# A change to a kernel

A Trainium2 kernel in raw Bass. Each change is traced through the code before it is run; then its result is given, and at the end why.

## The inputs

From the reference program:

~~~python
kernel_name = 'mk_sandwich_d2_jaxref_r8_72d48a'
~~~

The reference program's inputs, by name, type and shape:

~~~text
L0_attn_x: float32 [8, 512, 128]
L0_attn_ln1_w: float32 [6, 128]
L0_attn_ln1_b: float32 [6, 128]
L0_attn_wq: float32 [6, 128, 128]
L0_attn_wk: float32 [6, 128, 128]
L0_attn_wv: float32 [6, 128, 128]
L0_attn_wo: float32 [6, 128, 128]
L0_attn_bo: float32 [6, 128]
L0_attn_ln2_w: float32 [6, 128]
L0_attn_ln2_b: float32 [6, 128]
L0_attn_w1: float32 [6, 128, 512]
L0_attn_w2: float32 [6, 512, 128]
L0_ffn_W_fc: float32 [512, 128]
L0_ffn_W_proj: float32 [128, 512]
L1_attn_Win: float32 [128, 128]
L1_attn_bin_: float32 [128]
L1_attn_A_log: float32 [128, 64]
L1_attn_B: float32 [128, 64]
L1_attn_C: float32 [128, 64]
L1_attn_Dp: float32 [128]
L1_attn_dt: float32 [128]
L1_attn_Wout: float32 [128, 128]
L1_attn_bout: float32 [128]
L1_ffn_W_r: float32 [128, 128]
L1_ffn_W_k: float32 [128, 128]
L1_ffn_W_v: float32 [128, 128]
L1_ffn_mu_r: float32 [128]
L1_ffn_mu_k: float32 [128]
~~~

## The kernel

This version passes the check below. Parts that the changes do not touch are left out, as marked.

~~~python
import numpy as np
import concourse.bass as bass
from concourse import mybir
from contextlib import ExitStack
FP32 = mybir.dt.float32
F32R = mybir.dt.float32r
BF16 = mybir.dt.bfloat16
ALU = mybir.AluOpType
ACT = mybir.ActivationFunctionType
AX = mybir.AxisListType
P = 128
BATCH = 8
SEQ = 512
TILES = SEQ // P
LAYERS = 6
HEADS = 8
DH = P // HEADS
FB = 4
STATES = 64
BINS = 2 * SEQ // P
GROUP = 4
PAIRS = P // 2
EPS = 1e-5
LEAK = 0.01
BETA = 0.9
STEPS = 5
ITEMS = LAYERS * BATCH
def some(value):
    return not isinstance(value, int) or value > 0
def alone(eng, passed, value):
    if not isinstance(value, int):
        eng.sem_inc(passed, 1)
SHARED = [
# ... lines 34 to 64 left out
def seq(t, b):
    return t[:, bass.ds(b * SEQ, SEQ)]
def tile(t, b, j):
    return t[:, bass.ds(b * SEQ + j * P, P)]
# ... lines 69 to 96 left out
    last = (LAYERS - 1) % 2
# ... lines 98 to 100 left out
def live(n):
    if not isinstance(n, int):
        return True, True, True
    return n < ITEMS, 1 <= n <= ITEMS, 2 <= n <= ITEMS + 1
# ... lines 105 to 128 left out
def build(nc, x, qkv, wo, w1, w2, lnc, bo, fcT, proj, winT, woutT, alog, bmat, cmat, dtr, dp, bins_,
          bouts, wrT, wkT, wvT, mu, ident, cent, hmask, iota, fwd, fwdx, inv, out):
    ctx = ExitStack()
    with ctx:
        def sb(name, shape, dt=FP32):
            return ctx.enter_context(nc.sbuf_tensor(name, [P, *shape] if len(shape) == 1 else shape, dt))
        def sem(name):
            return ctx.enter_context(nc.semaphore(name))
        X = sb("X", [BATCH * SEQ])
        XI = sb("XI", [BATCH * SEQ])
        ID = sb("ID", [P])
        CENT = sb("CENT", [P])
        HMASK = sb("HMASK", [P])
        IOTA = sb("IOTA", [P])
        EIGHTH = sb("EIGHTH", [1, P])
        MHALF = sb("MHALF", [2 * TILES])
        IDB = sb("IDB", [P], BF16)
        QKV = [sb(f"QKV{s}", [3 * P]) for s in range(2)]
        WO = [sb(f"WO{s}", [P]) for s in range(2)]
        W1 = [sb(f"W1{s}", [FB * P]) for s in range(2)]
        W2 = [sb(f"W2{s}", [FB * P]) for s in range(2)]
        LNC = [sb(f"LNC{s}", [4]) for s in range(2)]
        BO = [sb(f"BO{s}", [1, P]) for s in range(2)]
        QKH = [sb(f"QKH{s}", [2 * P], F32R) for s in range(2)]
        QKL = [sb(f"QKL{s}", [2 * P], F32R) for s in range(2)]
        WV = [sb(f"WV{s}", [P]) for s in range(2)]
        W1H = [sb(f"W1H{s}", [FB * P], F32R) for s in range(2)]
        W1L = [sb(f"W1L{s}", [FB * P], F32R) for s in range(2)]
        BIAS = [sb(f"BIAS{s}", [2 + FB]) for s in range(2)]
        BM = [sb(f"BM{s}", [P]) for s in range(2)]
        LNP = [sb(f"LNP{i}", [P]) for i in range(2)]
        MBV = sb("MBV", [P])
        STATS, JOIN, RSTD = sb("STATS", [P, 2 * TILES, 6]), sb("JOIN", [P, 6, 2 * TILES]), sb("RSTD", [2 * TILES])
        ST1, MV1, VE1, R1 = sb("ST1", [24]), sb("MV1", [8]), sb("VE1", [4]), sb("R1", [4])
        ST2, MV2, VE2, R2 = sb("ST2", [24]), sb("MV2", [8]), sb("VE2", [4]), sb("R2", [4])
        XR = sb("XR", [SEQ])
        XTF = sb("XTF", [SEQ])
        XTH, XTL = sb("XTH", [SEQ], F32R), sb("XTL", [SEQ], F32R)
        QF, QB = sb("QF", [SEQ]), sb("QB", [SEQ])
        QMX, QSM, QRC = sb("QMX", [32]), sb("QSM", [32]), sb("QRC", [32])
        QS = sb("QS", [SEQ])
        NKM, KSM, KRC = sb("NKM", [1]), sb("KSM", [1]), sb("KRC", [1])
        EK, EKT = sb("EK", [SEQ]), sb("EKT", [SEQ])
        GT, CT, MM = sb("GT", [P]), sb("CT", [P]), sb("MM", [P])
        NM1, ST3, MV3, VE3, R3, NM3 = sb("NM1", [4]), sb("ST3", [24]), sb("MV3", [8]), sb("VE3", [4]), sb("R3", [4]), sb("NM3", [4])
        ST4, MV4, VE4, R4, NM2 = sb("ST4", [24]), sb("MV4", [8]), sb("VE4", [4]), sb("R4", [4]), sb("NM2", [4])
        STX, MVX = sb("STX", [BATCH * TILES * 6]), sb("MVX", [BATCH * TILES * 2])
        VEX, RX = sb("VEX", [BATCH * TILES]), sb("RX", [BATCH * TILES])
        XR2 = sb("XR2", [SEQ])
        X2H, X2L = sb("X2H", [SEQ], F32R), sb("X2L", [SEQ], F32R)
        HA = [sb(f"HA{i}", [SEQ]) for i in range(2)]
        HL = [sb(f"HL{i}", [SEQ]) for i in range(2)]
        FCT = sb("FCT", [FB * P])
        FCH, FCL = sb("FCH", [FB * P], F32R), sb("FCL", [FB * P], F32R)
        PROJ = sb("PROJ", [FB * P])
        SPK = [sb(f"SPK{i}", [SEQ], BF16) for i in range(STEPS)]
        YM, ACC, MEM = sb("YM", [SEQ]), sb("ACC", [SEQ]), sb("MEM", [SEQ])
        SH = sb("SH", [1 + SEQ])
        FWD = sb("FWD", [TILES * BINS * P])
        FWDX = sb("FWDX", [TILES * 2 * P])
        INV = sb("INV", [BINS * SEQ])
        BIG = sb("BIG", [PAIRS * P])
        E2 = BIG
        UALL = BIG[:, 0:BATCH * SEQ]
        YF = BIG[:, BATCH * SEQ:BATCH * SEQ + BINS * SEQ]
        ALOG, BMAT, CMAT, DTR = (sb(n, [PAIRS]) for n in ("ALOG", "BMAT", "CMAT", "DTR"))
        LA, CDB = sb("LA", [PAIRS]), sb("CDB", [PAIRS])
        E1 = sb("E1", [PAIRS * TILES])
        CE1 = sb("CE1", [PAIRS * 2 * TILES])
        DP = sb("DP", [1, P])
        KTM = sb("KTM", [TILES * P])
        KRE, KIM, KRE2 = sb("KRE", [TILES * P]), sb("KIM", [TILES * P]), sb("KRE2", [P])
        WINT, WOUTT, BIN, BOUT = (sb(n, [P]) for n in ("WINT", "WOUTT", "BIN", "BOUT"))
        WINC = sb("WINC", [P])
        WRT, WKT, WVT, MU = sb("WRT", [P]), sb("WKT", [P]), sb("WVT", [P]), sb("MU", [2])
        PS = [ctx.enter_context(nc.psum_tensor(f"PS{i}", [P, SEQ], FP32)) for i in range(8)]
        pXT, pQ, pK, pX2, pH, pY, pW = PS[0], PS[1], PS[2], PS[3], PS[4:6], PS[6], PS[7]
# ... lines 206 to 220 left out
        at = starts
# ... lines 222 to 267 left out
        W_LOADS = 6 * 16
        SSM_LOADS = 6 * 16
        LATE_LOADS = 13 * 16
        @block.tensor
        def _(pe):
            def mm(o, l, r, start=True, stop=True):
                return nc.tensor.matmul(o, l, r, start=start, stop=stop, skip_group_check=True)
            def split3(o, lh, ll, rh, rl):
                mm(o, ll, rh, True, False)
                mm(o, lh, rl, False, False)
                return mm(o, lh, rh, False, True)
            def transposes(o, i):
                for j in range(TILES):
                    last = nc.tensor.transpose(o[:, j * P:(j + 1) * P], i[:, j * P:(j + 1) * P], ID[:, :])
                return last
            def prepare(l, slot, times, part):
                if part == 0:
                    pe.wait_ge(s["w_in"][slot], times * W_LOADS)
                    pe.wait_ge(s["lnp"], l + 1)
                    if some(l):
                        pe.wait_ge(s["bm_out"], l)
                    mm(pW[:, 0:3 * P], LNP[0][:, :], QKV[slot][:, :]).then_inc(s["wqkv_ps"], 1)
                if part == 1:
                    pe.wait_ge(s["wqkv_out"], 2 * (l + 1))
                    mm(pW[:, :], LNP[1][:, :], W1[slot][:, :]).then_inc(s["w1_ps"], 1)
                if part == 2:
                    pe.wait_ge(s["w1_out"], l + 1)
                    mm(pW[:, 0:1], QKV[slot][:, 0:P], LNC[slot][:, 1:2])
                    mm(pW[:, 1:2], QKV[slot][:, 2 * P:3 * P], LNC[slot][:, 1:2])
                    for f in range(FB):
                        last = mm(pW[:, 2 + f:3 + f], W1[slot][:, f * P:(f + 1) * P], LNC[slot][:, 3:4])
                    last.then_inc(s["bias_ps"], 1)
                if part == 3:
                    pe.wait_ge(s["mbv"], l + 1)
                    mm(pW[:, 0:P], MBV[:, :], WO[slot][:, :], True, False)
                    mm(pW[:, 0:P], EIGHTH[0:1, :], BO[slot][0:1, :], False, True).then_inc(s["bm_ps"], 1)
            pe.wait_ge(s["c_in"], 3 * 16)
            pe.wait_ge(s["eighth"], 1)
            for part in range(4):
                prepare(0, 0, 1, part)
            def step(n, b, slots, following):
# ... lines 309 to 384 left out
            pe.wait_ge(s["bm_out"], LAYERS)
            mm(pW[:, :], CENT[:, :], FCT[:, :]).then_inc(s["fc_ps"], 1)
            pe.wait_ge(s["fc_out"], 1)
            mm(pW[:, 0:P], CENT[:, :], WINT[:, :]).then_inc(s["win_ps"], 1)
            pe.wait_ge(s["win_out"], 1)
            pe.wait_ge(s["ce1"], 1)
            pe.wait_ge(s["e2"], PAIRS // 4)
            for i in range(PAIRS):
                last = mm(pW[:, i * 8:i * 8 + 8], E2[:, i * P:(i + 1) * P], CE1[:, i * 8:i * 8 + 8])
            last.then_inc(s["k_ps"], 1)
            def spectrum(unit):
                part, k = divmod(unit, TILES)
                if unit == 0:
                    pe.wait_ge(s["ktm"], 1)
                elif k == 0:
                    pe.wait_ge(s["kf"], part)
                for j in range(TILES):
                    lhs = FWD[:, j * BINS * P + (part % 2) * SEQ + k * P:][:, 0:P]
                    if part == 1 and k == 0:
                        lhs = FWDX[:, j * 2 * P:j * 2 * P + P]
                    if part == 2:
                        lhs = FWDX[:, j * 2 * P + P:(j + 1) * 2 * P]
                    last = mm(pW[:, k * P:(k + 1) * P], lhs, KTM[:, j * P:(j + 1) * P], j == 0, j == TILES - 1)
                if k == TILES - 1 or part == 2:
                    last.then_inc(s["kf_ps"], 1)
            def spiking(n, live):
                if live(6):
                    i = n - 6
                    pe.wait_ge(s["c_xr"], at["c_xr"] + i + 1)
                    if some(i):
                        pe.wait_ge(s["c_xT"], at["c_xT"] + i)
                    transposes(pXT, QS).then_inc(s["c_xT_ps"], 1)
                if live(2):
                    i = n - 2
                    pe.wait_ge(s["s_xr"], i + 1)
                    if some(i):
                        pe.wait_ge(s["s_lo"], i)
                    transposes(pX2, XR2).then_inc(s["s_xT_ps"], 1)
                    pe.wait_ge(s["s_lo"], i + 1)
                    for f in range(FB):
                        o = slice(f * P, (f + 1) * P)
                        k = i * FB + f
                        if some(k - 1):
                            pe.wait_ge(s["s_relu"], at["s_relu"] + k - 1)
                        split3(pH[f % 2][:, :], FCH[:, o], FCL[:, o], X2H[:, :], X2L[:, :]).then_inc(s["s_h_ps"], 1)
                        if f >= 1:
                            proj_block(i, f - 1)
                    proj_block(i, FB - 1)
                if isinstance(n, int) and 2 <= n <= 5:
                    spectrum(n - 2)
                if isinstance(n, int) and 8 <= n <= 12:
                    spectrum(n - 4)
                if live(6):
                    i = n - 6
                    pe.wait_ge(s["c_xT"], at["c_xT"] + i + 1)
                    if some(i):
                        pe.wait_ge(s["c_u"], i)
                    for j in range(TILES):
                        last = mm(pK[:, j * P:(j + 1) * P], XTF[:, j * P:(j + 1) * P], WINC[:, :])
                    last.then_inc(s["c_u_ps"], 1)
                if live(3):
                    i = n - 3
                    if some(i):
                        pe.wait_ge(s["s_zc"], i)
                    for t in range(STEPS):
                        pe.wait_ge(s["s_spk"], i * STEPS + t + 1)
                        last = mm(pQ[:, :], IDB[:, :], SPK[t][:, :], t == 0, t == STEPS - 1)
                    last.then_inc(s["s_cnt"], 1)
            def proj_block(i, f):
                pe.wait_ge(s["s_sq"], at["s_sq"] + i * FB + f + 1)
                if f == 0:
                    if some(i):
                        pe.wait_ge(s["s_y1"], i)
                for j in range(TILES):
                    last = mm(pY[:, j * P:(j + 1) * P], HL[f % 2][:, j * P:(j + 1) * P],
                              PROJ[:, f * P:(f + 1) * P], f == 0 and j == 0, f == FB - 1)
                last.then_inc(s["s_y_ps"], 1)
# ... lines 462 to 525 left out
        def _(pool):
# ... lines 527 to 530 left out
            def rstd(mv, ve, r, eps, summed, count):
                pool.tensor_scalar(ve[:, :], mv[:, :].rearrange("p (j t) -> p j t", t=2)[:, :, 1], eps, 1.0,
                                   ALU.add, ALU.mult).then_inc(summed, 1)
                pool.wait_ge(summed, count)
                return pool.tensor_tensor(r[:, :], ve[:, :], MHALF[:, 0:TILES], ALU.pow)
# ... lines 536 to 577 left out
            def step(n, b, slots, following):
                has_n, has_p, _ = live(n)
                if has_n:
                    pool.wait_ge(s["xTf"], n + 1)
                    pool.tensor_tensor(XTL[:, :], XTF[:, :], XTH[:, :].bitcast(FP32), ALU.subtract).then_inc(s["xTl"], 1)
                has_next = not isinstance(n, int) or n < ITEMS - 1
                if has_p or has_next:
                    join(0 if has_next else TILES, 2 * TILES if has_p else TILES, n + 1)
                if has_n:
                    pool.wait_ge(s["qmax"], n + 1)
                    pool.tensor_tensor(heads(QB[:, :]), heads(QB[:, :]), QMX[:, :].unsqueeze(2).broadcast_to([P, 32, DH]),
                                       ALU.subtract).then_inc(s["q_sub"], 1)
                if has_next:
                    ln1_power(n + 1)
                if has_n:
                    pool.wait_ge(s["q_rec"], n + 1)
                    pool.tensor_tensor(heads(QB[:, :]), heads(QB[:, :]), QRC[:, :].unsqueeze(2).broadcast_to([P, 32, DH]),
                                       ALU.mult).then_inc(s["q_nrm"], 1)
            layers(pool, step)
            def add_to_x(b, z):
                return pool.tensor_tensor(seq(X, b), seq(X, b), z, ALU.add)
            def spiking(n, live):
                if live(5):
                    i = n - 5
                    pool.wait_ge(s["s_zc"], i + 1)
                    add_to_x(i, EK[:, :]).then_inc(s["s_x2"], 1)
                if live(0):
                    pool.wait_ge(s["s_iv"], at["s_iv"] + n + 1)
                    if some(n):
                        pool.wait_ge(s["s_zi"], n)
                        alone(pool, s["pool_passed"], n)
                    rstd(MV1, VE1, R1, EPS, s["si_ve"], at["si_ve"] + n + 1).then_inc(s["si_r"], 1)
                    mean_rstd(MV1, R1, NM1, s["si_r"], n + 1, s["si_mr"], n + 1).then_inc(s["s_ir"], 1)
                if live(1):
                    i = n - 1
                    pool.wait_ge(s["s_zi"], i + 1)
                    add_to_x(i, XR[:, :]).then_inc(s["s_x1"], 1)
                if live(4):
                    i = n - 4
                    pool.wait_ge(s["s_cv"], i + 1)
                    if some(i):
                        pool.wait_ge(s["s_zc"], i)
                        alone(pool, s["pool_passed"], i)
                    rstd(MV3, VE3, R3, EPS * STEPS * STEPS, s["sc_ve"], i + 1).then_inc(s["sc_r"], 1)
                    mean_rstd(MV3, R3, NM3, s["sc_r"], i + 1, s["sc_mr"], i + 1).then_inc(s["s_cr"], 1)
                if live(5):
                    i = n - 5
                    pool.wait_ge(s["c_xv"], at["c_xv"] + i + 1)
                    if some(i):
                        pool.wait_ge(s["c_xr"], at["c_xr"] + i)
                        alone(pool, s["pool_passed"], i)
                    rstd(MV4, VE4, R4, EPS, s["cx_ve"], at["cx_ve"] + i + 1).then_inc(s["c_rs"], 1)
                if live(1):
                    i = n - 1
                    pool.wait_ge(s["s_xv"], at["s_xv"] + i + 1)
                    if some(i):
                        pool.wait_ge(s["s_xr"], i)
                        alone(pool, s["pool_passed"], i)
                    rstd(MV2, VE2, R2, EPS, s["sx_ve"], at["sx_ve"] + i + 1).then_inc(s["s_xrs"], 1)
            pipeline(pool, 6, spiking)
            def project(item):
                pool.wait_ge(s["c_ov"], at["c_ov"] + item + 1)
                if some(item):
                    pool.wait_ge(s["c_zo"], item)
                rstd(MV3, VE3, R3, EPS, s["co_ve"], at["co_ve"] + item + 1).then_inc(s["co_r"], 1)
                mean_rstd(MV3, R3, NM3, s["co_r"], at["co_r"] + item + 1, s["co_mr"], at["co_mr"] + item + 1).then_inc(s["c_or"], 1)
                pool.wait_ge(s["c_zo"], item + 1)
                add_to_x(item, EK[:, :]).then_inc(s["c_x"], 1)
# ... lines 646 to 663 left out
        def _(act):
            def copy(o, i):
                return nc.scalar.activation(o, i, ACT.Copy)
            def normalise(o, i, r, nm):
                for j in range(TILES):
                    cols = slice(j * P, (j + 1) * P)
                    last = nc.scalar.activation(o[:, cols], i[:, cols] if not callable(i) else i(j), ACT.Identity,
                                                bias=nm[:, j:j + 1], scale=r[:, j:j + 1])
                return last
            def prepare(l, slot, times, part):
                if part == 0:
                    act.wait_ge(s["wqkv_ps"], l + 1)
                    copy(QKH[slot][:, :], pW[:, 0:2 * P]).then_inc(s["wqk_hi"], 1)
                    copy(WV[slot][:, :], pW[:, 2 * P:3 * P]).then_inc(s["wqkv_out"], 1)
                if part == 1:
                    act.wait_ge(s["w1_ps"], l + 1)
                    copy(W1H[slot][:, :], pW[:, :]).then_inc(s["w1_hi"], 1)
                if part == 2:
                    act.wait_ge(s["bias_ps"], l + 1)
                    copy(BIAS[slot][:, :], pW[:, 0:2 + FB]).then_inc(s["bias_out"], 1)
                if part == 3:
                    act.wait_ge(s["bm_ps"], l + 1)
                    copy(BM[slot][:, :], pW[:, 0:P]).then_inc(s["bm_out"], 1)
# ... lines 687 to 690 left out
            for p4 in range(PAIRS // 4):
                act.wait_ge(s["e2_arg"], p4 + 1)
                nc.scalar.activation(E2[:, p4 * 512:(p4 + 1) * 512], E2[:, p4 * 512:(p4 + 1) * 512], ACT.Exp).then_inc(s["e2"], 1)
            for part in range(4):
                prepare(0, 0, 1, part)
            def scaled(o, b, first, src=XI, r=RSTD):
                for j in range(TILES):
                    last = nc.scalar.activation(o[:, j * P:(j + 1) * P], tile(src, b, j), ACT.Copy,
                                                scale=r[:, first + j:first + j + 1])
                return last
            def step(n, b, slots, following):
                has_n, has_p, has_m = live(n)
                has_next = not isinstance(n, int) or n < ITEMS - 1
                wa, wp, wf = slots
                m = n - 2
                k0 = m * FB
                def ha(f):
                    if not has_m:
                        return
                    act.wait_ge(s["h_ps"], k0 + f + 1)
                    if some(k0 + f - 1):
                        act.wait_ge(s["hl"], k0 + f - 1)
                    nc.scalar.activation(HA[f % 2][:, :], pH[f % 2][:, :], ACT.Identity,
                                         bias=BIAS[wf][:, 2 + f:3 + f]).then_inc(s["ha"], 1)
                def part(i):
                    if following is not None:
                        prepare(*following, i)
                ha(0)
                ha(1)
                if has_n:
                    act.wait_ge(s["xT_ps"], n + 1)
                    copy(XTH[:, :], pXT[:, :])
                    copy(XTF[:, :], pXT[:, :]).then_inc(s["xTf"], 1)
                part(0)
                ha(2)
                part(1)
                if has_n:
                    act.wait_ge(s["q_ps"], n + 1)
                    nc.scalar.activation(QF[:, :], pQ[:, :], ACT.Identity, bias=BIAS[wa][:, 0:1]).then_inc(s["q_fm"], 1)
                    act.wait_ge(s["kmax"], n + 1)
                    nc.scalar.activation(EK[:, :], pK[:, :], ACT.Exp, bias=NKM[:, 0:1], accum_out=KSM[:, 0:1]).then_inc(s["ek"], 1)
                ha(3)
                if has_n:
                    act.wait_ge(s["ekT_ps"], n + 1)
                    copy(EKT[:, :], pXT[:, :]).then_inc(s["ek_tm"], 1)
                part(2)
                if has_p:
                    act.wait_ge(s["ln2_rstd"], n)
                    scaled(XR2, before(b, 1), TILES).then_inc(s["xr2"], 1)
                if has_n:
                    act.wait_ge(s["g_ps"], n + 1)
                    copy(GT[:, :], pK[:, 0:P]).then_inc(s["gt"], 1)
                if has_p:
                    act.wait_ge(s["x2T_ps"], n)
                    copy(X2H[:, :], pX2[:, :]).then_inc(s["x2h"], 1)
                if has_n:
                    act.wait_ge(s["q_sub"], n + 1)
                    nc.scalar.activation(QB[:, :], QB[:, :], ACT.Exp).then_inc(s["q_exp"], 1)
                if has_next:
                    act.wait_ge(s["ln1_rstd"], n + 2)
                    scaled(XR, before(b, -1), 0).then_inc(s["xr"], 1)
                part(3)
# ... lines 753 to 755 left out
            act.wait_ge(s["fc_ps"], 1)
            copy(FCH[:, :], pW[:, :]).then_inc(s["fc_hi"], 1)
            act.wait_ge(s["win_ps"], 1)
            copy(WINC[:, :], pW[:, 0:P]).then_inc(s["win_out"], 1)
            def spiking(n, live):
                if live(3):
                    i = n - 3
                    act.wait_ge(s["s_y_ps"], at["s_y_ps"] + (i + 1) * FB)
                    if some(i):
                        act.wait_ge(s["s_acc"], i * (STEPS - 1))
                    copy(YM[:, :], pY[:, :]).then_inc(s["s_y1"], 1)
                if live(2):
                    i = n - 2
                    act.wait_ge(s["s_xrs"], at["s_xrs"] + i + 1)
                    if some(i):
                        act.wait_ge(s["s_xT_ps"], at["s_xT_ps"] + i)
                    scaled(XR2, i, 0, X, R2).then_inc(s["s_xr"], 1)
                if live(6):
                    i = n - 6
                    act.wait_ge(s["c_rs"], at["c_rs"] + i + 1)
                    if some(i):
                        act.wait_ge(s["c_xT_ps"], at["c_xT_ps"] + i)
                    scaled(QS, i, 0, X, R4).then_inc(s["c_xr"], 1)
                if live(2):
                    act.wait_ge(s["s_xT_ps"], at["s_xT_ps"] + n - 2 + 1)
                    copy(X2H[:, :], pX2[:, :]).then_inc(s["s_hi"], 1)
                if live(0):
                    act.wait_ge(s["s_ir"], at["s_ir"] + n + 1)
                    if some(n):
                        act.wait_ge(s["s_x1"], n)
                    normalise(XR[:, :], lambda j: tile(XI, n, j), R1, NM1).then_inc(s["s_zi"], 1)
                if isinstance(n, int) and n == 1:
                    act.wait_ge(s["k_ps"], 1)
                    for h in range(2):
                        last = copy(KTM[:, :].rearrange("p (q h i) -> p h i q", q=TILES, h=2)[:, h],
                                    pW[:, :].rearrange("p (i h q) -> p h i q", h=2, q=TILES)[:, h])
                    last.then_inc(s["k_out"], 1)
                if live(6):
                    i = n - 6
                    act.wait_ge(s["c_xT_ps"], at["c_xT_ps"] + i + 1)
                    if some(i):
                        act.wait_ge(s["c_u_ps"], at["c_u_ps"] + i)
                    copy(XTF[:, :], pXT[:, :]).then_inc(s["c_xT"], 1)
                if live(2):
                    i = n - 2
                    for f in range(FB):
                        k = i * FB + f
                        act.wait_ge(s["s_h_ps"], at["s_h_ps"] + k + 1)
                        nc.scalar.activation(HA[f % 2][:, :], pH[f % 2][:, :], ACT.Relu).then_inc(s["s_relu"], 1)
                        act.wait_ge(s["s_relu"], at["s_relu"] + k + 1)
                        if some(k - 1):
                            act.wait_ge(s["s_y_ps"], at["s_y_ps"] + k - 1)
                        nc.scalar.activation(HL[f % 2][:, :], HA[f % 2][:, :], ACT.Square).then_inc(s["s_sq"], 1)
                if live(4):
                    i = n - 4
                    act.wait_ge(s["s_cr"], i + 1)
                    if some(i):
                        act.wait_ge(s["s_x2"], i)
                    normalise(EK[:, :], pQ[:, :], R3, NM3).then_inc(s["s_zc"], 1)
                for part, (when, o, width) in enumerate(((5, KRE, SEQ), (11, KIM, SEQ), (12, KRE2, P))):
                    if isinstance(n, int) and n == when:
                        act.wait_ge(s["kf_ps"], part + 1)
                        copy(o[:, :], pW[:, 0:width]).then_inc(s["kf"], 1)
            pipeline(act, 6, spiking)
            def inverse(g, i):
# ... lines 821 to 862 left out
        def _(dve):
            tt, ts, stt = nc.vector.tensor_tensor, nc.vector.tensor_scalar, nc.vector.scalar_tensor_tensor
            def stats(src, st, mv, parted, count):
                for j in range(TILES):
                    last = nc.vector.bn_stats(st[:, j * 6:(j + 1) * 6], src(j))
                last.then_inc(parted, 1)
                dve.wait_ge(parted, count)
                alone(dve, s["dve_passed"], count)
                for j in range(TILES):
                    last = nc.vector.bn_aggr(mv[:, 2 * j:2 * j + 2], st[:, j * 6:(j + 1) * 6])
                return last
            nc.vector.memset(EIGHTH[0:1, :], 1.0 / HEADS).then_inc(s["eighth"], 1)
            def prepare(l, slot, times, part):
                if part == 0:
                    dve.wait_ge(s["w_in"][slot], times * W_LOADS)
                    ts(LNP[0][:, :], CENT[:, :], LNC[slot][:, 0:1], None, ALU.mult)
                    ts(LNP[1][:, :], CENT[:, :], LNC[slot][:, 2:3], None, ALU.mult).then_inc(s["lnp"], 1)
                if part == 1:
                    dve.wait_ge(s["wqk_hi"], l + 1)
                    dve.wait_ge(s["wqkv_out"], 2 * l + 1)
                    tt(QKL[slot][:, :], pW[:, 0:2 * P], QKH[slot][:, :].bitcast(FP32), ALU.subtract).then_inc(s["wqkv_out"], 1)
                if part == 2:
                    dve.wait_ge(s["w1_hi"], l + 1)
                    tt(W1L[slot][:, :], pW[:, :], W1H[slot][:, :].bitcast(FP32), ALU.subtract).then_inc(s["w1_out"], 1)
                if part == 3:
                    dve.wait_ge(s["bias_out"], l + 1)
                    ts(MBV[:, :], HMASK[:, :], BIAS[slot][:, 1:2], None, ALU.mult).then_inc(s["mbv"], 1)
                if part == 4:
                    dve.wait_ge(s["bm_out"], l + 1)
                    dve.sem_inc(s["w_ready"], 1)
# ... lines 893 to 917 left out
            nc.vector.tensor_copy(IDB[:, :], ID[:, :])
            nc.vector.memset(SH[:, 0:1], 0.0).then_inc(s["sh0"], 1)
            prepare(0, 0, 1, 0)
            dve.wait_ge(s["x_in"], 16 * BATCH)
            with dve.Fori(0, BATCH) as b:
                for j in range(TILES):
                    last = nc.vector.bn_stats(STX[:, bass.ds(b * (TILES * 6) + j * 6, 6)], tile(X, b, j))
                last.then_inc(s["i_st"], 1)
            dve.wait_ge(s["i_st"], BATCH)
            for b in range(BATCH):
                for j in range(b * TILES, (b + 1) * TILES):
                    last = nc.vector.bn_aggr(MVX[:, 2 * j:2 * j + 2], STX[:, 6 * j:6 * j + 6])
                last.then_inc(s["i_var"], 1)
            for part in range(1, 5):
                prepare(0, 0, 1, part)
            dve.wait_ge(s["i_var"], BATCH)
            for b in range(BATCH):
# ... lines 935 to 945 left out
            def step(n, b, slots, following):
# ... lines 947 to 1022 left out
            dve.wait_ge(s["fc_hi"], 1)
            tt(FCL[:, :], pW[:, :], FCH[:, :].bitcast(FP32), ALU.subtract).then_inc(s["fc_out"], 1)
            def spiking(n, live):
                if isinstance(n, int) and n == 2:
                    dve.wait_ge(s["k_out"], 1)
                    tt(KTM[0:1, 0:P], KTM[0:1, 0:P], DP[0:1, :], ALU.add).then_inc(s["ktm"], 1)
                if live(4):
                    i = n - 4
                    dve.wait_ge(s["s_cnt"], at["s_cnt"] + i + 1)
                    if some(i):
                        dve.wait_ge(s["s_cr"], i)
                        alone(dve, s["dve_passed"], i)
                    stats(lambda j: pQ[:, j * P:(j + 1) * P], ST3, MV3, s["scv_st"], i + 1).then_inc(s["s_cv"], 1)
                if live(0):
                    if some(n):
                        dve.wait_ge(s["s_ir"], at["s_ir"] + n)
                        alone(dve, s["dve_passed"], n)
                    stats(lambda j: tile(XI, n, j), ST1, MV1, s["siv_st"], at["siv_st"] + n + 1).then_inc(s["s_iv"], 1)
                if live(5):
                    i = n - 5
                    dve.wait_ge(s["s_x2"], i + 1)
                    if some(i):
                        dve.wait_ge(s["c_rs"], at["c_rs"] + i)
                    alone(dve, s["dve_passed"], i + 1)
                    stats(lambda j: tile(X, i, j), ST4, MV4, s["cxv_st"], at["cxv_st"] + i + 1).then_inc(s["c_xv"], 1)
                if live(2):
                    i = n - 2
                    dve.wait_ge(s["s_hi"], at["s_hi"] + i + 1)
                    tt(X2L[:, :], pX2[:, :], X2H[:, :].bitcast(FP32), ALU.subtract).then_inc(s["s_lo"], 1)
                if live(1):
                    i = n - 1
                    dve.wait_ge(s["s_x1"], i + 1)
                    if some(i):
                        dve.wait_ge(s["s_xrs"], at["s_xrs"] + i)
                    alone(dve, s["dve_passed"], i + 1)
                    stats(lambda j: tile(X, i, j), ST2, MV2, s["sxv_st"], at["sxv_st"] + i + 1).then_inc(s["s_xv"], 1)
                if live(3):
                    i = n - 3
                    dve.wait_ge(s["s_y1"], i + 1)
                    if some(i):
                        dve.wait_ge(s["s_cnt"], at["s_cnt"] + i)
                    mem = YM
                    for t in range(STEPS):
                        ts(SPK[t][:, :], mem[:, :], 1.0, None, ALU.is_gt).then_inc(s["s_spk"], 1)
                        if t == STEPS - 1:
                            break
                        stt(out=ACC[:, :], in0=mem[:, :], scalar=BETA, in1=YM[:, :], op0=ALU.mult,
                            op1=ALU.add).then_inc(s["s_acc"], 1)
                        dve.wait_ge(s["s_spk"], i * STEPS + t + 1)
                        dve.wait_ge(s["s_acc"], i * (STEPS - 1) + t + 1)
                        mem = MEM
                        tt(MEM[:, :], ACC[:, :], SPK[t][:, :], ALU.subtract).then_inc(s["s_mem"], 1)
                        dve.wait_ge(s["s_mem"], i * (STEPS - 1) + t + 1)
                if live(6):
                    i = n - 6
                    dve.wait_ge(s["c_u_ps"], at["c_u_ps"] + i + 1)
                    tt(tiles(UALL[:, bass.ds(i * SEQ, SEQ)]), tiles(pK[:, :]), BIN[:, :].unsqueeze(1).broadcast_to([P, TILES, P]),
                       ALU.add).then_inc(s["c_u"], 1)
            pipeline(dve, 6, spiking)
            def forward(g, k):
# ... lines 1083 to 1133 left out
_ARGS = ["x", "qkv", "wo", "w1", "w2", "lnc", "bo", "fcT", "proj", "winT", "woutT", "alog", "bmat", "cmat", "dtr", "dp",
# ... lines 1135 to 1151 left out
def kernel(**inputs):
# ... lines 1153 to 1190 left out
    for name in _ARGS:
        v = np.ascontiguousarray(lay[name])
        arrays[f"in_{name}"] = v
        args.append(nc.dram_tensor(f"in_{name}", v.shape, mybir.dt.from_np(v.dtype), kind="ExternalInput").ap())
    args.append(nc.dram_tensor("out_0", (BATCH, SEQ, P), FP32, kind="ExternalOutput").ap())
# ... lines 1196 to 1199 left out
~~~

## The check

Each version is built for the chip and then run in the instruction-level simulator with its race detector on. The run must end, and the outputs must be finite and agree with the reference within bounds. A version can fail by a data race, a semaphore race, a deadlock, NaN or inf, wrong values, a read of memory that it has not written, or a refusal by the build. The simulator fills memory that was never written with NaN and refuses most reads of bytes that still belong to an earlier tile.

## Change 1, to the kernel above

~~~diff
--- before.py
+++ after.py
@@ -305,6 +305,13 @@
             pe.wait_ge(s["eighth"], 1)
             for part in range(4):
                 prepare(0, 0, 1, part)
+                if part == 0:
+                    pe.wait_ge(s["ce1"], 1)
+                pe.wait_ge(s["e2"], (part + 1) * PAIRS // 16)
+                for i in range(part * PAIRS // 4, (part + 1) * PAIRS // 4):
+                    last = mm(pH[0][:, i * 8:i * 8 + 8], E2[:, i * P:(i + 1) * P], CE1[:, i * 8:i * 8 + 8])
+            last.then_inc(s["k_ps"], 1)
+            pe.wait_ge(s["k_out"], 1)
             def step(n, b, slots, following):
                 has_n, has_p, has_m = live(n)
                 wa, wp, wf = slots
@@ -387,11 +394,6 @@
             pe.wait_ge(s["fc_out"], 1)
             mm(pW[:, 0:P], CENT[:, :], WINT[:, :]).then_inc(s["win_ps"], 1)
             pe.wait_ge(s["win_out"], 1)
-            pe.wait_ge(s["ce1"], 1)
-            pe.wait_ge(s["e2"], PAIRS // 4)
-            for i in range(PAIRS):
-                last = mm(pW[:, i * 8:i * 8 + 8], E2[:, i * P:(i + 1) * P], CE1[:, i * 8:i * 8 + 8])
-            last.then_inc(s["k_ps"], 1)
             def spectrum(unit):
                 part, k = divmod(unit, TILES)
                 if unit == 0:
@@ -408,34 +410,42 @@
                 if k == TILES - 1 or part == 2:
                     last.then_inc(s["kf_ps"], 1)
             def spiking(n, live):
+                m = n - 2
+                def hidden(f):
+                    if not live(2):
+                        return
+                    if f == 0:
+                        pe.wait_ge(s["s_lo"], m + 1)
+                    k = m * FB + f
+                    if some(k - 1):
+                        pe.wait_ge(s["s_relu"], at["s_relu"] + k - 1)
+                    o = slice(f * P, (f + 1) * P)
+                    split3(pH[f % 2][:, :], FCH[:, o], FCL[:, o], X2H[:, :], X2L[:, :]).then_inc(s["s_h_ps"], 1)
+                def projected(f):
+                    if live(2):
+                        proj_block(m, f)
+                hidden(0)
+                hidden(1)
+                projected(0)
+                hidden(2)
+                projected(1)
+                hidden(3)
                 if live(6):
                     i = n - 6
                     pe.wait_ge(s["c_xr"], at["c_xr"] + i + 1)
                     if some(i):
                         pe.wait_ge(s["c_xT"], at["c_xT"] + i)
                     transposes(pXT, QS).then_inc(s["c_xT_ps"], 1)
-                if live(2):
-                    i = n - 2
-                    pe.wait_ge(s["s_xr"], i + 1)
-                    if some(i):
-                        pe.wait_ge(s["s_lo"], i)
+                projected(2)
+                if live(1):
+                    pe.wait_ge(s["s_xr"], n)
                     transposes(pX2, XR2).then_inc(s["s_xT_ps"], 1)
-                    pe.wait_ge(s["s_lo"], i + 1)
-                    for f in range(FB):
-                        o = slice(f * P, (f + 1) * P)
-                        k = i * FB + f
-                        if some(k - 1):
-                            pe.wait_ge(s["s_relu"], at["s_relu"] + k - 1)
-                        split3(pH[f % 2][:, :], FCH[:, o], FCL[:, o], X2H[:, :], X2L[:, :]).then_inc(s["s_h_ps"], 1)
-                        if f >= 1:
-                            proj_block(i, f - 1)
-                    proj_block(i, FB - 1)
-                if isinstance(n, int) and 2 <= n <= 5:
+                if isinstance(n, int) and n <= 5:
+                    spectrum(n)
+                if isinstance(n, int) and 8 <= n <= 10:
                     spectrum(n - 2)
-                if isinstance(n, int) and 8 <= n <= 12:
-                    spectrum(n - 4)
+                projected(3)
                 if live(6):
-                    i = n - 6
                     pe.wait_ge(s["c_xT"], at["c_xT"] + i + 1)
                     if some(i):
                         pe.wait_ge(s["c_u"], i)
@@ -597,10 +607,21 @@
             def add_to_x(b, z):
                 return pool.tensor_tensor(seq(X, b), seq(X, b), z, ALU.add)
             def spiking(n, live):
+                if live(1):
+                    i = n - 1
+                    pool.wait_ge(s["s_zi"], i + 1)
+                    add_to_x(i, XR[:, :]).then_inc(s["s_x1"], 1)
                 if live(5):
                     i = n - 5
                     pool.wait_ge(s["s_zc"], i + 1)
                     add_to_x(i, EK[:, :]).then_inc(s["s_x2"], 1)
+                if live(1):
+                    i = n - 1
+                    pool.wait_ge(s["s_xv"], at["s_xv"] + i + 1)
+                    if some(i):
+                        pool.wait_ge(s["s_xr"], i)
+                        alone(pool, s["pool_passed"], i)
+                    rstd(MV2, VE2, R2, EPS, s["sx_ve"], at["sx_ve"] + i + 1).then_inc(s["s_xrs"], 1)
                 if live(0):
                     pool.wait_ge(s["s_iv"], at["s_iv"] + n + 1)
                     if some(n):
@@ -608,10 +629,6 @@
                         alone(pool, s["pool_passed"], n)
                     rstd(MV1, VE1, R1, EPS, s["si_ve"], at["si_ve"] + n + 1).then_inc(s["si_r"], 1)
                     mean_rstd(MV1, R1, NM1, s["si_r"], n + 1, s["si_mr"], n + 1).then_inc(s["s_ir"], 1)
-                if live(1):
-                    i = n - 1
-                    pool.wait_ge(s["s_zi"], i + 1)
-                    add_to_x(i, XR[:, :]).then_inc(s["s_x1"], 1)
                 if live(4):
                     i = n - 4
                     pool.wait_ge(s["s_cv"], i + 1)
@@ -627,13 +644,6 @@
                         pool.wait_ge(s["c_xr"], at["c_xr"] + i)
                         alone(pool, s["pool_passed"], i)
                     rstd(MV4, VE4, R4, EPS, s["cx_ve"], at["cx_ve"] + i + 1).then_inc(s["c_rs"], 1)
-                if live(1):
-                    i = n - 1
-                    pool.wait_ge(s["s_xv"], at["s_xv"] + i + 1)
-                    if some(i):
-                        pool.wait_ge(s["s_xr"], i)
-                        alone(pool, s["pool_passed"], i)
-                    rstd(MV2, VE2, R2, EPS, s["sx_ve"], at["sx_ve"] + i + 1).then_inc(s["s_xrs"], 1)
             pipeline(pool, 6, spiking)
             def project(item):
                 pool.wait_ge(s["c_ov"], at["c_ov"] + item + 1)
@@ -693,6 +703,11 @@
                 nc.scalar.activation(E2[:, p4 * 512:(p4 + 1) * 512], E2[:, p4 * 512:(p4 + 1) * 512], ACT.Exp).then_inc(s["e2"], 1)
             for part in range(4):
                 prepare(0, 0, 1, part)
+            act.wait_ge(s["k_ps"], 1)
+            for h in range(2):
+                last = copy(KTM[:, :].rearrange("p (q h i) -> p h i q", q=TILES, h=2)[:, h],
+                            pH[0][:, :].rearrange("p (i h q) -> p h i q", h=2, q=TILES)[:, h])
+            last.then_inc(s["k_out"], 1)
             def scaled(o, b, first, src=XI, r=RSTD):
                 for j in range(TILES):
                     last = nc.scalar.activation(o[:, j * P:(j + 1) * P], tile(src, b, j), ACT.Copy,
@@ -758,61 +773,59 @@
             act.wait_ge(s["win_ps"], 1)
             copy(WINC[:, :], pW[:, 0:P]).then_inc(s["win_out"], 1)
             def spiking(n, live):
-                if live(3):
-                    i = n - 3
-                    act.wait_ge(s["s_y_ps"], at["s_y_ps"] + (i + 1) * FB)
-                    if some(i):
-                        act.wait_ge(s["s_acc"], i * (STEPS - 1))
-                    copy(YM[:, :], pY[:, :]).then_inc(s["s_y1"], 1)
-                if live(2):
-                    i = n - 2
-                    act.wait_ge(s["s_xrs"], at["s_xrs"] + i + 1)
-                    if some(i):
-                        act.wait_ge(s["s_xT_ps"], at["s_xT_ps"] + i)
-                    scaled(XR2, i, 0, X, R2).then_inc(s["s_xr"], 1)
+                m = n - 2
+                def squared(f):
+                    if not live(2):
+                        return
+                    k = m * FB + f
+                    act.wait_ge(s["s_h_ps"], at["s_h_ps"] + k + 1)
+                    nc.scalar.activation(HA[f % 2][:, :], pH[f % 2][:, :], ACT.Relu).then_inc(s["s_relu"], 1)
+                    act.wait_ge(s["s_relu"], at["s_relu"] + k + 1)
+                    if some(k - 1):
+                        act.wait_ge(s["s_y_ps"], at["s_y_ps"] + k - 1)
+                    nc.scalar.activation(HL[f % 2][:, :], HA[f % 2][:, :], ACT.Square).then_inc(s["s_sq"], 1)
+                squared(0)
+                squared(1)
                 if live(6):
                     i = n - 6
                     act.wait_ge(s["c_rs"], at["c_rs"] + i + 1)
                     if some(i):
                         act.wait_ge(s["c_xT_ps"], at["c_xT_ps"] + i)
                     scaled(QS, i, 0, X, R4).then_inc(s["c_xr"], 1)
-                if live(2):
-                    act.wait_ge(s["s_xT_ps"], at["s_xT_ps"] + n - 2 + 1)
+                squared(2)
+                if live(1):
+                    i = n - 1
+                    act.wait_ge(s["s_xrs"], at["s_xrs"] + i + 1)
+                    if some(i):
+                        act.wait_ge(s["s_xT_ps"], at["s_xT_ps"] + i)
+                    scaled(XR2, i, 0, X, R2).then_inc(s["s_xr"], 1)
+                squared(3)
+                if live(1):
+                    act.wait_ge(s["s_xT_ps"], at["s_xT_ps"] + n)
                     copy(X2H[:, :], pX2[:, :]).then_inc(s["s_hi"], 1)
+                if live(6):
+                    i = n - 6
+                    act.wait_ge(s["c_xT_ps"], at["c_xT_ps"] + i + 1)
+                    if some(i):
+                        act.wait_ge(s["c_u_ps"], at["c_u_ps"] + i)
+                    copy(XTF[:, :], pXT[:, :]).then_inc(s["c_xT"], 1)
                 if live(0):
                     act.wait_ge(s["s_ir"], at["s_ir"] + n + 1)
                     if some(n):
                         act.wait_ge(s["s_x1"], n)
                     normalise(XR[:, :], lambda j: tile(XI, n, j), R1, NM1).then_inc(s["s_zi"], 1)
-                if isinstance(n, int) and n == 1:
-                    act.wait_ge(s["k_ps"], 1)
-                    for h in range(2):
-                        last = copy(KTM[:, :].rearrange("p (q h i) -> p h i q", q=TILES, h=2)[:, h],
-                                    pW[:, :].rearrange("p (i h q) -> p h i q", h=2, q=TILES)[:, h])
-                    last.then_inc(s["k_out"], 1)
-                if live(6):
-                    i = n - 6
-                    act.wait_ge(s["c_xT_ps"], at["c_xT_ps"] + i + 1)
-                    if some(i):
-                        act.wait_ge(s["c_u_ps"], at["c_u_ps"] + i)
-                    copy(XTF[:, :], pXT[:, :]).then_inc(s["c_xT"], 1)
                 if live(2):
-                    i = n - 2
-                    for f in range(FB):
-                        k = i * FB + f
-                        act.wait_ge(s["s_h_ps"], at["s_h_ps"] + k + 1)
-                        nc.scalar.activation(HA[f % 2][:, :], pH[f % 2][:, :], ACT.Relu).then_inc(s["s_relu"], 1)
-                        act.wait_ge(s["s_relu"], at["s_relu"] + k + 1)
-                        if some(k - 1):
-                            act.wait_ge(s["s_y_ps"], at["s_y_ps"] + k - 1)
-                        nc.scalar.activation(HL[f % 2][:, :], HA[f % 2][:, :], ACT.Square).then_inc(s["s_sq"], 1)
+                    act.wait_ge(s["s_y_ps"], at["s_y_ps"] + (m + 1) * FB)
+                    if some(m):
+                        act.wait_ge(s["s_acc"], m * (STEPS - 1))
+                    copy(YM[:, :], pY[:, :]).then_inc(s["s_y1"], 1)
                 if live(4):
                     i = n - 4
                     act.wait_ge(s["s_cr"], i + 1)
                     if some(i):
                         act.wait_ge(s["s_x2"], i)
                     normalise(EK[:, :], pQ[:, :], R3, NM3).then_inc(s["s_zc"], 1)
-                for part, (when, o, width) in enumerate(((5, KRE, SEQ), (11, KIM, SEQ), (12, KRE2, P))):
+                for part, (when, o, width) in enumerate(((3, KRE, SEQ), (9, KIM, SEQ), (10, KRE2, P))):
                     if isinstance(n, int) and n == when:
                         act.wait_ge(s["kf_ps"], part + 1)
                         copy(o[:, :], pW[:, 0:width]).then_inc(s["kf"], 1)
@@ -919,19 +932,20 @@
             nc.vector.memset(SH[:, 0:1], 0.0).then_inc(s["sh0"], 1)
             prepare(0, 0, 1, 0)
             dve.wait_ge(s["x_in"], 16 * BATCH)
-            with dve.Fori(0, BATCH) as b:
-                for j in range(TILES):
-                    last = nc.vector.bn_stats(STX[:, bass.ds(b * (TILES * 6) + j * 6, 6)], tile(X, b, j))
-                last.then_inc(s["i_st"], 1)
-            dve.wait_ge(s["i_st"], BATCH)
+            for b in range(BATCH + 1):
+                if b < BATCH:
+                    for j in range(b * TILES, (b + 1) * TILES):
+                        last = nc.vector.bn_stats(STX[:, 6 * j:6 * j + 6], X[:, j * P:(j + 1) * P])
+                    last.then_inc(s["i_st"], 1)
+                if b:
+                    dve.wait_ge(s["i_st"], b)
+                    for j in range((b - 1) * TILES, b * TILES):
+                        last = nc.vector.bn_aggr(MVX[:, 2 * j:2 * j + 2], STX[:, 6 * j:6 * j + 6])
+                    last.then_inc(s["i_var"], 1)
             for b in range(BATCH):
-                for j in range(b * TILES, (b + 1) * TILES):
-                    last = nc.vector.bn_aggr(MVX[:, 2 * j:2 * j + 2], STX[:, 6 * j:6 * j + 6])
-                last.then_inc(s["i_var"], 1)
-            for part in range(1, 5):
-                prepare(0, 0, 1, part)
-            dve.wait_ge(s["i_var"], BATCH)
-            for b in range(BATCH):
+                if b % 2 == 0:
+                    prepare(0, 0, 1, b // 2 + 1)
+                dve.wait_ge(s["i_var"], b + 1)
                 dve.wait_ge(s["i_rstd"], b + 1)
                 for j in range(b * TILES, (b + 1) * TILES):
                     last = ts(XI[:, j * P:(j + 1) * P], X[:, j * P:(j + 1) * P], MVX[:, 2 * j:2 * j + 1], RX[:, j:j + 1],
@@ -943,6 +957,8 @@
                     last = nc.vector.bn_stats(STATS[:, first + j, :], tile(XI, b, j))
                 return last
             ln_stats(0, 0).then_inc(s["stats_ready"], 1)
+            dve.wait_ge(s["k_out"], 1)
+            tt(KTM[0:1, 0:P], KTM[0:1, 0:P], DP[0:1, :], ALU.add).then_inc(s["ktm"], 1)
             def step(n, b, slots, following):
                 has_n, has_p, has_m = live(n)
                 wa, wp, wf = slots
@@ -1022,33 +1038,16 @@
             dve.wait_ge(s["resid2"], ITEMS)
             dve.wait_ge(s["fc_hi"], 1)
             tt(FCL[:, :], pW[:, :], FCH[:, :].bitcast(FP32), ALU.subtract).then_inc(s["fc_out"], 1)
+            def bn_parts(src, st, half, parted):
+                for j in range(2 * half, 2 * half + 2):
+                    last = nc.vector.bn_stats(st[:, j * 6:(j + 1) * 6], src(j))
+                if half:
+                    last.then_inc(parted, 1)
+            def bn_join(st, mv):
+                for j in range(TILES):
+                    last = nc.vector.bn_aggr(mv[:, 2 * j:2 * j + 2], st[:, j * 6:(j + 1) * 6])
+                return last
             def spiking(n, live):
-                if isinstance(n, int) and n == 2:
-                    dve.wait_ge(s["k_out"], 1)
-                    tt(KTM[0:1, 0:P], KTM[0:1, 0:P], DP[0:1, :], ALU.add).then_inc(s["ktm"], 1)
-                if live(4):
-                    i = n - 4
-                    dve.wait_ge(s["s_cnt"], at["s_cnt"] + i + 1)
-                    if some(i):
-                        dve.wait_ge(s["s_cr"], i)
-                        alone(dve, s["dve_passed"], i)
-                    stats(lambda j: pQ[:, j * P:(j + 1) * P], ST3, MV3, s["scv_st"], i + 1).then_inc(s["s_cv"], 1)
-                if live(0):
-                    if some(n):
-                        dve.wait_ge(s["s_ir"], at["s_ir"] + n)
-                        alone(dve, s["dve_passed"], n)
-                    stats(lambda j: tile(XI, n, j), ST1, MV1, s["siv_st"], at["siv_st"] + n + 1).then_inc(s["s_iv"], 1)
-                if live(5):
-                    i = n - 5
-                    dve.wait_ge(s["s_x2"], i + 1)
-                    if some(i):
-                        dve.wait_ge(s["c_rs"], at["c_rs"] + i)
-                    alone(dve, s["dve_passed"], i + 1)
-                    stats(lambda j: tile(X, i, j), ST4, MV4, s["cxv_st"], at["cxv_st"] + i + 1).then_inc(s["c_xv"], 1)
-                if live(2):
-                    i = n - 2
-                    dve.wait_ge(s["s_hi"], at["s_hi"] + i + 1)
-                    tt(X2L[:, :], pX2[:, :], X2H[:, :].bitcast(FP32), ALU.subtract).then_inc(s["s_lo"], 1)
                 if live(1):
                     i = n - 1
                     dve.wait_ge(s["s_x1"], i + 1)
@@ -1056,23 +1055,64 @@
                         dve.wait_ge(s["s_xrs"], at["s_xrs"] + i)
                     alone(dve, s["dve_passed"], i + 1)
                     stats(lambda j: tile(X, i, j), ST2, MV2, s["sxv_st"], at["sxv_st"] + i + 1).then_inc(s["s_xv"], 1)
+                def parts(t, half):
+                    if t == 0 and live(0):
+                        if half == 0 and some(n):
+                            dve.wait_ge(s["s_ir"], at["s_ir"] + n)
+                            alone(dve, s["dve_passed"], n)
+                        return bn_parts(lambda j: tile(XI, n, j), ST1, half, s["siv_st"])
+                    if t == 1 and live(4):
+                        if half == 0:
+                            dve.wait_ge(s["s_cnt"], at["s_cnt"] + n - 3)
+                            if some(n - 4):
+                                dve.wait_ge(s["s_cr"], n - 4)
+                            alone(dve, s["dve_passed"], n - 3)
+                        return bn_parts(lambda j: pQ[:, j * P:(j + 1) * P], ST3, half, s["scv_st"])
+                    if t == 2 and live(5):
+                        if half == 0:
+                            dve.wait_ge(s["s_x2"], n - 4)
+                            if some(n - 5):
+                                dve.wait_ge(s["c_rs"], at["c_rs"] + n - 5)
+                            alone(dve, s["dve_passed"], n - 4)
+                        return bn_parts(lambda j: tile(X, n - 5, j), ST4, half, s["cxv_st"])
+                def joined(t):
+                    if t == 1 and live(0):
+                        dve.wait_ge(s["siv_st"], at["siv_st"] + n + 1)
+                        alone(dve, s["dve_passed"], n + 1)
+                        bn_join(ST1, MV1).then_inc(s["s_iv"], 1)
+                    if t == 2 and live(4):
+                        dve.wait_ge(s["scv_st"], n - 3)
+                        alone(dve, s["dve_passed"], n - 3)
+                        bn_join(ST3, MV3).then_inc(s["s_cv"], 1)
+                    if t == 3 and live(5):
+                        dve.wait_ge(s["cxv_st"], at["cxv_st"] + n - 4)
+                        alone(dve, s["dve_passed"], n - 4)
+                        bn_join(ST4, MV4).then_inc(s["c_xv"], 1)
+                i = n - 3
                 if live(3):
-                    i = n - 3
                     dve.wait_ge(s["s_y1"], i + 1)
                     if some(i):
                         dve.wait_ge(s["s_cnt"], at["s_cnt"] + i)
-                    mem = YM
-                    for t in range(STEPS):
+                mem = YM
+                for t in range(STEPS):
+                    if live(3):
+                        if t:
+                            dve.wait_ge(s["s_mem"], i * (STEPS - 1) + t)
                         ts(SPK[t][:, :], mem[:, :], 1.0, None, ALU.is_gt).then_inc(s["s_spk"], 1)
-                        if t == STEPS - 1:
-                            break
-                        stt(out=ACC[:, :], in0=mem[:, :], scalar=BETA, in1=YM[:, :], op0=ALU.mult,
-                            op1=ALU.add).then_inc(s["s_acc"], 1)
+                        if t < STEPS - 1:
+                            stt(out=ACC[:, :], in0=mem[:, :], scalar=BETA, in1=YM[:, :], op0=ALU.mult,
+                                op1=ALU.add).then_inc(s["s_acc"], 1)
+                    joined(t)
+                    parts(t, 0)
+                    if live(3) and t < STEPS - 1:
                         dve.wait_ge(s["s_spk"], i * STEPS + t + 1)
                         dve.wait_ge(s["s_acc"], i * (STEPS - 1) + t + 1)
                         mem = MEM
                         tt(MEM[:, :], ACC[:, :], SPK[t][:, :], ALU.subtract).then_inc(s["s_mem"], 1)
-                        dve.wait_ge(s["s_mem"], i * (STEPS - 1) + t + 1)
+                    parts(t, 1)
+                    if t == 3 and live(1):
+                        dve.wait_ge(s["s_hi"], at["s_hi"] + n)
+                        tt(X2L[:, :], pX2[:, :], X2H[:, :].bitcast(FP32), ALU.subtract).then_inc(s["s_lo"], 1)
                 if live(6):
                     i = n - 6
                     dve.wait_ge(s["c_u_ps"], at["c_u_ps"] + i + 1)
~~~

### Trace

1. Hunks in order.
- PE prologue: 16 `E2`×`CE1` products after each `prepare` part, into `pH[0]`; waits `ce1`, `e2`, `k_out`; inc `k_ps`.
- PE late block: the old product into `pW` is removed, with its `ce1` and `e2` waits.
- PE `spiking`: split into `hidden`/`projected`; `pX2` transposes move from stage 2 to stage 1; the spectrum runs at n 0..5 and 8..10.
- Pool: both stage 1 blocks move up.
- ACT prologue: `KTM` copy from `pH[0]`.
- ACT `spiking`: reordered; `XR2`/`X2H` move to stage 1, `YM` to stage 2, `kf` copies to n = 3, 9, 10.
- DVE prologue: `Fori` unrolled, `bn_aggr` staggered, `prepare` mixed into the `XI` loop, `DP` add moved up.
- DVE `spiking`: stats split in halves between the spike steps; `X2L` moves to stage 1.

2. Do the new products read finished `E2`? PAIRS = 64, so the waits are 4, 8, 12, 16. Each `e2` increment covers 512 columns, which is 4 pairs. Part 0 reads pairs 0..15 and part 3 reads 48..63. The counts match, and `ce1` is waited for in part 0. Columns i*8 to i*8+8 reach 512, one bank. Each matmul has start=True and stands alone; the Trainium skill's PSUM page says such a flag clears bits and not data, so earlier columns stay.

3. Who else touches `pH[0]`? ACT copies it after `k_ps`, and PE holds at `pe.wait_ge(s["k_out"], 1)` before any `step`. PE write and ACT read are therefore apart. Operands are FP32 in SBUF and the output is FP32 in PSUM, legal as before.

4. Can the prologue lock? ACT does 16 exps, then parts 0..3, then waits `k_ps`. PE part 0 needs `lnp` from DVE part 0, issued before the stats. DVE b=0 runs part 1, needing `wqk_hi`; PE has already issued that matmul before its `e2` wait. b=2 runs part 2 (`w1_hi`), b=4 part 3, b=6 part 4 (`bm_out`). Each is supplied by PE and ACT one part earlier. All eight `i_var` increments precede this loop, so the pool gets its inputs. The producers of `ce1`, `e2_arg` and `i_rstd` are in lines left out; nothing printed makes them depend on the `XI` loop.

5. DVE statistics: b=0 writes STX group 0; b=1 writes group 1, waits `i_st` 1, aggregates group 0; b=8 waits 8 and aggregates group 7. `XI` for b waits `i_var` b+1 and `i_rstd` b+1. The same-engine read is covered by a semaphore, as the Vector page asks. Index `X[:, j*P...]` with j up to 31 equals the old tile.

6. Is `DP` loaded at the earlier add? `SSM_LOADS` is 6, and the left-over arguments ALOG, BMAT, CMAT, DTR, DP and IOTA number six; `LATE_LOADS` is 13: FCT, PROJ, WINT, WOUTT, BIN, BOUT, WRT, WKT, WVT, MU, FWD, FWDX, INV. So `DP` falls in the group that the `E2` inputs need, and the add waits `k_out`, which follows `e2`. The load wait itself is left out. `FWD` shares the late count with `FCT`, which PE multiplies before stage n=0.

7. Spectrum units: n=0..5 give 0..5, n=8..10 give 6..8. Unit 3 (n=3) raises `kf_ps` to 1; ACT copies at n=3; unit 4 waits `kf` 1. Unit 7 (n=9) raises it to 2; ACT copies at n=9; unit 8 waits `kf` 2 and raises `kf_ps` to 3 at n=10. The old list skipped n=6,7 too, consistent with a dynamic loop there, and nothing printed uses `pW` inside it. Unit 0 follows `win_out` and waits `ktm`.

8. `X2H` is now written one trip earlier; do the matmuls of the previous item still read it? At n, hidden(0..3) read item n-2; then transposes for item n-1 increment `s_xT_ps`. The TensorE page states that matmuls start and complete in program order, so the increment ACT waits for covers those reads. `X2L` follows `s_hi`. Is `pX2` free without the removed `s_lo` wait? hidden(0) waits `s_lo >= n-1`, exactly item n-2; at n=8 stage 2 is live, and at n=1 there is no previous item. At n=1, ACT had waited `x2T_ps` after the last layer write of `XR2`.

9. `pH`, `HA`, `HL`: k=2 waits relu 1, k=3 waits relu 2, and in a middle trip m=4 k=16 waits relu 15. hidden(2) follows projected(0), hidden(3) follows projected(1). HL for k waits `s_y_ps` k-1. `pY` restart waits `s_y1 >= m`; ACT makes that copy at the previous trip's end. No overlap appears.

10. `YM` is written at n for item n-2 while DVE uses item n-3. ACT waits `s_acc >= m*4`. Item m-1's fourth `stt` reaches m*4, and it is the last `YM` reader, `ts` at t=0 being earlier in DVE's FIFO. That count is reached at t=3 before the `s_hi` wait, and ACT issues `X2H` before `YM`, so neither waits on the other.

11. Spike chain: the trailing `s_mem` wait became `i*4+t` ahead of the next `ts`; for i=0, t=1 it is 1, for i=7, t=4 it is 32. `ACC` and `SPK` are waited for before `MEM`. At t=4 no ACC or MEM is made. PE's read of `SPK` is guarded by `s_cnt >= i`.

12. Split stats: each of `siv_st`, `scv_st`, `cxv_st` rises once, at half 1, and is waited for at the next t with n+1, n-3, n-4, equal to item+1. MV buffers: `s_ir`, `s_cr`, `c_rs` waits stay at half 0. Each new dynamic wait before a bn instruction has its `alone`. ACT reads `pQ` only after `s_cr`, which follows `s_cv`; PE rewrites it after `s_zc`.

13. Cycle search for a full trip. Pool: `s_zi` n (ACT trip n-1), `s_zc` n-4 (ACT n-1), then `s_xv` from DVE's first block, which needs only `s_x1`. DVE t=1 needs `s_cnt` of item n-4 (PE n-1), t=2 needs `s_x2`, already issued by the pool. ACT `QS` uses `c_rs` of trip n-1; `XR2` uses `s_xrs`; PE transposes follow; `X2H` frees DVE t=3. ACT `XR` needs `s_ir`, which Pool raises after `s_iv` from DVE t=1. PE counts need `s_zc` n-3, from `s_cv` at t=2. ACT's `EK` follows `YM`, which needs projected(3) and `s_acc`; PE projected(3) precedes the counts. At the end, c_u needs `XTF`, before `YM`. No cycle.

14. Names: PE's second live(6) block reuses `i = n - 6` from the first; nothing between reassigns it. `m` serves `YM`.

15. Forecast. No fault was found. The riskiest access is the early `X2H` overwrite, closed by the `s_xT_ps` increment behind the hidden matmuls and by `s_lo` in hidden(0). Residual doubt lies in the unprinted prologue producers and load waits. The version is expected to pass.

Verdict before the run: it passes the check (chance of passing: 86 in 100).

### Result

The version passed the check.

## Why change 1 passed

A near version deadlocked:

~~~text
DeadlockException: Deadlock detected!
simulate(): machine quiescent with 57 timeline(s) still parked — deadlock:
  core 0 I-181: parked on SemWait { wait: SyncWait { sync_type: semaphore, id: 121, ant_name: Some("d_out"), wait_mode: sem_ge_reg, wait_value: None, wait_reg: Some("SP_tmp_178") }, receive_overhead_ns: 0 }
  core 0 I-1913: parked on SemWait { wait: SyncWait { sync_type: semaphore, id: 178, ant_name: Some("s_xr"), wait_mode: sem_ge_imm, wait_value: Some(1), wait_reg: None }, receive_overhead_ns: 29 }
  core 0 I-3427: parked on SemWait { wait: SyncWait { sync_type: semaphore, id: 208, ant_name: Some("i_var"), wait_mode: sem_ge_imm, wait_valu
~~~

From that version to this one:

~~~diff
--- before.py
+++ after.py
@@ -608,8 +608,19 @@
                 return pool.tensor_tensor(seq(X, b), seq(X, b), z, ALU.add)
             def spiking(n, live):
+                if live(1):
+                    i = n - 1
+                    pool.wait_ge(s["s_zi"], i + 1)
+                    add_to_x(i, XR[:, :]).then_inc(s["s_x1"], 1)
                 if live(5):
                     i = n - 5
                     pool.wait_ge(s["s_zc"], i + 1)
                     add_to_x(i, EK[:, :]).then_inc(s["s_x2"], 1)
+                if live(1):
+                    i = n - 1
+                    pool.wait_ge(s["s_xv"], at["s_xv"] + i + 1)
+                    if some(i):
+                        pool.wait_ge(s["s_xr"], i)
+                        alone(pool, s["pool_passed"], i)
+                    rstd(MV2, VE2, R2, EPS, s["sx_ve"], at["sx_ve"] + i + 1).then_inc(s["s_xrs"], 1)
                 if live(0):
                     pool.wait_ge(s["s_iv"], at["s_iv"] + n + 1)
@@ -619,8 +630,4 @@
                     rstd(MV1, VE1, R1, EPS, s["si_ve"], at["si_ve"] + n + 1).then_inc(s["si_r"], 1)
                     mean_rstd(MV1, R1, NM1, s["si_r"], n + 1, s["si_mr"], n + 1).then_inc(s["s_ir"], 1)
-                if live(1):
-                    i = n - 1
-                    pool.wait_ge(s["s_zi"], i + 1)
-                    add_to_x(i, XR[:, :]).then_inc(s["s_x1"], 1)
                 if live(4):
                     i = n - 4
@@ -638,11 +645,4 @@
                         alone(pool, s["pool_passed"], i)
                     rstd(MV4, VE4, R4, EPS, s["cx_ve"], at["cx_ve"] + i + 1).then_inc(s["c_rs"], 1)
-                if live(1):
-                    i = n - 1
-                    pool.wait_ge(s["s_xv"], at["s_xv"] + i + 1)
-                    if some(i):
-                        pool.wait_ge(s["s_xr"], i)
-                        alone(pool, s["pool_passed"], i)
-                    rstd(MV2, VE2, R2, EPS, s["sx_ve"], at["sx_ve"] + i + 1).then_inc(s["s_xrs"], 1)
             pipeline(pool, 6, spiking)
             def project(item):
~~~

The easiest place to break was the order between the Vector and Pool engines in stage 1. DVE's `spiking` now opens with `dve.wait_ge(s["s_x1"], i + 1)`, and only later, in `joined(1)`, raises `s_iv` for item n. In the near version Pool waited `pool.wait_ge(s["s_iv"], at["s_iv"] + n + 1)` before `add_to_x(i, XR[:, :]).then_inc(s["s_x1"], 1)`. At n=1, DVE needs `s_x1` 1, while Pool needs the second `s_iv` increment before it can give it: a cycle.

The passing version puts `pool.wait_ge(s["s_zi"], i + 1)` and that add first. `s_zi` 1 comes from ACT's trip n=0, so DVE proceeds.

The message fits. PE is parked on `s_xr` with value 1, its n=1 wait, behind `s_xrs`, which needs `s_xv`. The wait printed as `i_var` is likely Pool's `s_iv` on a shared semaphore; `SHARED` and the `at` table are left out and the value is cut off.

The old kernel had this same Pool order, but its DVE did the live(0) stats before waiting for `s_x1`, which protected it. That blocking waits on in-order streams must not form a cycle follows from the code.

The trace in hindsight. The forecast was right. Step 13 decided it: it walks Pool as `s_zi`, `s_zc`, then `s_xv`, the order that avoids the cycle. It never sets `s_iv` against `s_x1`, and step 15 names the `X2H` overwrite as riskiest, so the real risk was closed only in passing. One false claim in step 13: "which needs only `s_x1`". That block also waits `s_xrs` up to item i-1 when `some(i)`; Pool raised it in its previous trip, so the conclusion stands. Steps 4 and 6 rested on left-out producers and on a guess at which loads make up 6 and 13; the pass settles those doubts for the simulator. The chip was not run.

To carry over. When one engine's waits are moved to the front of a software-pipelined trip, check at the first trip where two stages are live that the engine raising that semaphore does not first wait for something the moved engine raises later in the trip.
